# A change to a kernel

A Trainium2 kernel in Tile. Each change is traced through the code before it is run; then its result is given, and at the end why.

## The inputs

The reference program's inputs, by name, type and shape:

~~~text
x: float32 [6250, 128]
src: int32 [206250]
dst: int32 [206250]
edge_attr_128: float32 [206250, 128]
L0_gnn_W_w: float32 [128, 128]
L0_gnn_W_b: float32 [128]
L0_gnn_a_w: float32 [256, 1]
L0_gnn_a_b: float32 [1]
L1_gnn_ln_gamma: float32 [128]
L1_gnn_ln_beta: float32 [128]
L1_gnn_phi_w1: float32 [128, 128]
L1_gnn_phi_b1: float32 [128]
L1_gnn_phi_w2: float32 [128, 128]
L1_gnn_phi_b2: float32 [128]
L1_gnn_theta_w: float32 [128, 128]
L1_gnn_theta_b: float32 [128]
L2_gnn_Wl: float32 [128, 128]
L2_gnn_bl: float32 [128]
L2_gnn_Wr: float32 [128, 128]
L2_gnn_br: float32 [128]
L3_gnn_W: float32 [128, 128]
L3_gnn_att_src: float32 [1, 4, 32]
L3_gnn_att_dst: float32 [1, 4, 32]
L3_gnn_bias: float32 [128]
~~~

## The kernel

This version passes the check below. Parts that the changes do not touch are left out, as marked.

~~~python
from contextlib import ExitStack
import concourse.bass as bass
import concourse.tile as tile
from concourse import mybir
from concourse.bass import ds
from concourse.masks import make_identity
from concourse._compat import with_exitstack
F32 = mybir.dt.float32
I32 = mybir.dt.int32
BF16 = mybir.dt.bfloat16
AF = mybir.ActivationFunctionType
ALU = mybir.AluOpType
AX = mybir.AxisListType
N = 6250
D = 128
E = 206250
HEADS = 4
HD = D // HEADS
P = 128
NJ = 49
NP = P * NJ
NT = NP + P
TAIL = N - (NJ - 1) * P
J = 36
NG = -(-E // (P * J))
EP = NG * P * J
K = 4
KM = 12
CJ = 7
NC = NJ // CJ
DW = D + HEADS
EPS = 1e-5
NB = NJ + 1
W = 36
TE = EP // P
CH = -(-TE // P)
TP = CH * P
FAR = -1e30
@with_exitstack
def tile_gnn(ctx: ExitStack, tc: tile.TileContext, t: dict, out: bass.AP):
    nc = tc.nc
    x, src, dst, edge_attr = t["x"], t["src"], t["dst"], t["edge_attr_128"]
    consts = ctx.enter_context(tc.tile_pool(name="consts", bufs=1))
    keep = ctx.enter_context(tc.tile_pool(name="keep", bufs=1))
    dram = ctx.enter_context(tc.tile_pool(name="dram", bufs=1, space=bass.MemoryType.DRAM))
    X = keep.tile([P, NJ, D], F32, name="X")
    H = keep.tile([P, NJ, D], F32, name="H")
    asrc = keep.tile([P, NJ, HEADS], F32, name="asrc")
    adst = keep.tile([P, NJ, HEADS], F32, name="adst")
    amax = keep.tile([P, NJ, HEADS], F32, name="amax")
    nc.vector.memset(X[:, NJ - 1 :, :], 0.0)
    def node_rows(ap, j0, j1):
        return ap[j0 * P : j1 * P].rearrange("(j p) d -> p j d", p=P)
    nc.sync.dma_start(X[:, : NJ - 1, :], node_rows(x, 0, NJ - 1))
    nc.sync.dma_start(X[:TAIL, NJ - 1, :], x[(NJ - 1) * P :])
    top = consts.tile([P, 1], F32, name="top")
    nc.vector.memset(top, 3 * FAR)
    total = consts.tile([P, 1], F32, name="total")
    nc.vector.memset(total, 0.0)
    U = keep.tile([P, NJ, DW], F32, name="U")
    SLD = keep.tile([P, NJ, 2, NB], F32, name="SLD")
    ident = consts.tile([P, P], F32, name="ident")
    make_identity(nc, ident)
    ones = consts.tile([P, P], F32, name="ones")
    nc.vector.memset(ones, 1.0)
    eps = consts.tile([P, 1], F32, name="eps")
    nc.vector.memset(eps, EPS)
    before = consts.tile([P, P], F32, name="before")
    nc.gpsimd.affine_select(out=before, in_=ones, pattern=[[-1, P]], compare_op=ALU.is_gt,
                            fill=0.0, base=0, channel_multiplier=1)
    spare_i = consts.tile([P, 1], I32, name="spare_i")
    nc.gpsimd.iota(spare_i, pattern=[[0, 1]], base=NP, channel_multiplier=1)
    spare = consts.tile([P, 1], F32, name="spare")
    nc.vector.tensor_copy(spare, spare_i)
    node_i = consts.tile([P, NJ], I32, name="node_i")
    nc.gpsimd.iota(node_i, pattern=[[P, NJ]], base=0, channel_multiplier=1)
    pad = consts.tile([P, NJ], F32, name="pad")
    nc.vector.tensor_scalar(pad, node_i, float(N), FAR, op0=ALU.is_ge, op1=ALU.mult)
    def weight(name):
        w = consts.tile([D, D], F32, name="w_" + name)
        nc.scalar.dma_start(w, t[name])
        return w
    def row(ap, name, n=D):
        r = consts.tile([P, n], F32, name="r_" + name)
        nc.scalar.dma_start(r, bass.AP(tensor=ap.tensor, offset=ap.offset, ap=[[0, P], [1, n]]))
        return r
    w0 = weight("L0_gnn_W_w")
    b0 = row(t["L0_gnn_W_b"], "b0")
# ... lines 89 to 93 left out
    w1 = weight("L1_gnn_phi_w1")
    b1 = consts.tile([D, 1], F32, name="b1")
    nc.scalar.dma_start(b1, t["L1_gnn_phi_b1"].rearrange("(d o) -> d o", o=1))
    w2 = weight("L1_gnn_phi_w2")
    b2 = row(t["L1_gnn_phi_b2"], "b2")
# ... lines 99 to 106 left out
    w3 = consts.tile([D, D], F32, name="w3")
# ... lines 108 to 110 left out
    def tables(name, width, n):
        return [dram.tile([NT, width], F32, name=f"{name}{k}") for k in range(n)]
    t0h = dram.tile([NP, D], F32, name="t0h")
    t0p = dram.tile([NP, 1], F32, name="t0p")
    t0q = dram.tile([NP, 1], F32, name="t0q")
    t1x = dram.tile([NP, D], F32, name="t1x")
    t2x = dram.tile([NP, DW], F32, name="t2x")
    t3h = dram.tile([NP, DW], F32, name="t3h")
    t3a = dram.tile([NP, HEADS], F32, name="t3a")
    t3d = dram.tile([NP, 2 * HEADS], F32, name="t3d")
    sums = [tables("s0_", D, K), tables("s1_", D, K), tables("s2_", DW, K), tables("s3_", DW, K)]
    maxima = tables("m3_", HEADS, KM)
    edge_e = dram.tile([NG, P, J], F32, name="edge_e")
    to_src = dram.tile([NG, P, J], I32, name="to_src")
    to_dst = dram.tile([NG, P, J], I32, name="to_dst")
    zero = consts.tile([P, 10 * DW], F32, name="zero")
    nc.vector.memset(zero, 0.0)
    for layer in sums:
        for tab in layer:
# ... lines 130 to 133 left out
            )
    def of_group(ap, g):
        return ap[ds(g, 1)].rearrange("o p j -> (o p) j")
    src_g = src.rearrange("(g p j) -> g p j", p=P, j=J)
    dst_g = dst.rearrange("(g p j) -> g p j", p=P, j=J)
    attr_g = edge_attr.rearrange("(g p j) d -> g p (j d)", p=P, j=J)
    def chunk(ap, c):
        return node_rows(ap, c * CJ, (c + 1) * CJ)
    def cols(c):
        return slice(c * CJ, (c + 1) * CJ)
    def spread(col, w=D):
        return col[:, :, None].to_broadcast([P, CJ, w])
    def along(r, w=D):
        return r[:, None, :].to_broadcast([P, CJ, w])
    def centred(pool, v):
        mean = pool.tile([P, CJ], F32, name="mean")
        nc.vector.tensor_reduce(mean, v, AX.X, ALU.add)
        nc.vector.tensor_scalar_mul(mean, mean, 1.0 / D)
        d = pool.tile([P, CJ, D], F32, name="centred")
        nc.vector.tensor_sub(d, v, spread(mean))
        sq = pool.tile([P, CJ, D], F32, name="sq")
        nc.scalar.activation(sq, d, AF.Square)
        r = pool.tile([P, CJ], F32, name="rstd")
        nc.vector.tensor_reduce(r, sq, AX.X, ALU.add)
        nc.scalar.activation(r, r, AF.Sqrt, bias=eps, scale=1.0 / D)
        nc.vector.reciprocal(r, r)
        return d, r
    def norm_relu(pool, v, to):
        d, r = centred(pool, v)
        nc.vector.scalar_tensor_tensor(to, d, 0.0, spread(r), op0=ALU.max, op1=ALU.mult)
    def transposed(pool, psum, v, name):
        o = pool.tile([D, CJ, P], F32, name=name)
        for a in range(0, CJ, 4):
            n = min(4, CJ - a)
            ps = psum.tile([D, 4, P], F32, name="tr")
            for i in range(n):
                nc.tensor.transpose(ps[:, i, :], v[:, a + i, :], ident)
            nc.scalar.copy(o[:, a : a + n, :], ps[:, :n, :])
        return o
    def linear(psum, pairs, to, bias):
        for a in range(0, CJ, 4):
            n = min(4, CJ - a)
            ps = psum.tile([P, 4, D], F32, name="lin")
# ... lines 177 to 185 left out
    def summed(pool, layer, c, width):
        acc = pool.tile([P, CJ, width], F32, name="acc")
        nc.sync.dma_start(acc, chunk(layer[0], c))
        for k in range(1, len(layer)):
            part = pool.tile([P, CJ, width], F32, name="part", bufs=3)
            nc.sync.dma_start(part, chunk(layer[k], c))
            nc.vector.tensor_add(acc, acc, part)
        return acc
    def load_indices(pool, g, *which):
        got = []
        for i, ap in enumerate(which):
            v = pool.tile([P, J], I32, name=f"index{i}")
            nc.sync.dma_start(v, of_group(ap, g))
            got.append(v)
        return got
    def as_float(pool, v, name):
        f = pool.tile([P, J], F32, name=name)
        nc.vector.tensor_copy(f, v)
        return f
    def gather(to, table, idx, c):
        nc.gpsimd.indirect_dma_start(
            out=to, out_offset=None, in_=table,
            in_offset=bass.IndirectOffsetOnAxis(ap=idx[:, c : c + 1], axis=0))
    def scatter(table, idx, c, what, add=True):
        more = {"compute_op": ALU.add} if add else {}
        nc.gpsimd.indirect_dma_start(
            out=table, out_offset=bass.IndirectOffsetOnAxis(ap=idx[:, c : c + 1], axis=0),
            in_=what, in_offset=None, **more)
    def across(psum, idx_f, c0, n):
        ps = psum.tile([P, 4, P], F32, name="across")
        for i in range(n):
            nc.tensor.transpose(ps[:, i, :], idx_f[:, c0 + i : c0 + i + 1].to_broadcast([P, P]), ident)
        return ps
    def same(pool, psum, idx_f, c0, n, op=ALU.is_equal):
        ps = across(psum, idx_f, c0, n)
        s = pool.tile([P, 4, P], F32, name="same")
        nc.vector.tensor_tensor(s[:, :n, :], ps[:, :n, :],
                                idx_f[:, c0 : c0 + n, None].to_broadcast([P, n, P]), op)
        return s
    row1_i = consts.tile([P, P], I32, name="row1_i")
    nc.gpsimd.iota(row1_i, pattern=[[1, P]], base=1, channel_multiplier=0)
    row1 = consts.tile([P, P], BF16, name="row1")
    nc.vector.tensor_copy(row1, row1_i)
    flag = consts.tile([1, 1], I32, name="flag")
    with tc.tile_pool(name="s", bufs=1) as sc:
        def filled(name, shape, pattern, base=0, mult=0, dt=BF16):
            o = sc.tile(shape, dt, name=name)
            with tc.tile_pool(name="si", bufs=1) as short:
                v = short.tile(shape, I32, name="iota_i")
                nc.gpsimd.iota(v, pattern=pattern, base=base, channel_multiplier=mult)
                nc.vector.tensor_copy(o, v)
            return o
        of_block = filled("of_block", [P, NJ, W], [[1, NJ], [0, W]])
        of_slot = filled("of_slot", [P, P, W], [[1, P], [0, W]])
        block = filled("block", [P, NJ], [[1, NJ]], dt=F32)
        later = sc.tile([P, P], BF16, name="later")
# ... lines 242 to 244 left out
        up = sc.tile([P, 2 * W], BF16, name="up")
        nc.vector.memset(up[:, :W], 0.0)
        nc.vector.memset(up[:, W:], 1.0)
        own = sc.tile([NJ, NJ, W], BF16, name="own")
# ... lines 249 to 251 left out
        ones_b = sc.tile([P, P], BF16, name="ones_b")
        nc.vector.memset(ones_b, 1.0)
        tab = sc.tile([P, 4, TP], BF16, name="tab")
        t0 = sc.tile([P, NJ], F32, name="t0")
        t0_i = sc.tile([P, NJ], I32, name="t0_i")
        wrong = sc.tile([P, 1], F32, name="wrong")
        with tc.tile_pool(name="sl", bufs=1) as load, tc.tile_pool(
            name="slp", bufs=2, space=bass.MemoryType.PSUM
        ) as psum:
            full = (TE // P) * P
            rest = TE - full
            def tiles_of(name, ap, shift):
                v = load.tile([P, CH, P], I32, name=name)
# ... lines 265 to 272 left out
                f = load.tile([P, CH, P], F32, name=name + "_f")
# ... lines 274 to 280 left out
            last_i = load.tile([P, CH], I32, name="last_i")
            nc.vector.tensor_single_scalar(last_i, dst_v[:, :, P - 1], 7, op=ALU.logical_shift_right)
            last = load.tile([P, CH], F32, name="last")
            nc.vector.tensor_copy(last, last_i)
            pads = load.tile([P, CH], F32, name="pads")
            nc.vector.tensor_scalar(pads, dst_f[:, :, P - 1], float(N), 64.0, op0=ALU.is_ge, op1=ALU.mult)
            nc.vector.tensor_add(last, last, pads)
            less = load.tile([P, NJ, CH], F32, name="less")
            nc.vector.tensor_tensor(less, last[:, None, :].to_broadcast([P, NJ, CH]),
                                    block[:, :, None].to_broadcast([P, NJ, CH]), ALU.is_lt)
            n_less = load.tile([P, NJ], F32, name="n_less")
            nc.vector.tensor_reduce(n_less, less, AX.X, ALU.add)
            ps = psum.tile([P, NJ], F32, name="t0p")
# ... lines 294 to 296 left out
            val = load.tile([P, TP], I32, name="val")
            tmp = load.tile([P, TP], I32, name="tmp")
            for i, f in enumerate((src_f, dst_f)):
                for c in range(0, CH, 4):
                    n = min(4, CH - c)
                    pt = psum.tile([P, 4, P], F32, name="pt")
# ... lines 303 to 309 left out
                if i == 1:
                    far = load.tile([P, TP], BF16, name="far")
                    nc.vector.tensor_scalar(far, val, float(N), 64.0, op0=ALU.is_ge, op1=ALU.mult)
                    nc.vector.tensor_add(tab[:, 3, :], tab[:, 3, :], far)
        placed = sc.tile([P, NJ], F32, name="placed")
        with tc.tile_pool(name="sw", bufs=2) as pool, tc.tile_pool(
            name="sp", bufs=1, space=bass.MemoryType.PSUM
        ) as psum:
            for B in range(NJ):
                t = nc.values_load(t0_i[0:1, B : B + 1], engines=[mybir.EngineType.DVE],
                                   min_val=0, max_val=TP - W)
                win = pool.tile([P, 4, W], BF16, name="win")
                nc.vector.tensor_copy(win, tab[:, :, ds(t, W)])
                a = pool.tile([P, W], BF16, name="a")
                nc.vector.tensor_scalar(a, win[:, 3, :], float(B), 64.0, op0=ALU.not_equal, op1=ALU.mult)
                nc.vector.tensor_add(a, a, win[:, 2, :])
                q = pool.tile([P, NB, W], BF16, name="q")
                nc.vector.tensor_tensor(q[:, :NJ, :], of_block, a[:, None, :].to_broadcast([P, NJ, W]),
                                        ALU.is_equal)
                pc = psum.tile([NJ, W], F32, name="pc", bufs=2)
                for k in range(W):
                    nc.tensor.matmul(pc, q[:, :NJ, k], up[:, W - k : 2 * W - k], start=(k == 0), stop=(k == W - 1))
                cum = pool.tile([NJ, W], BF16, name="cum")
                nc.scalar.copy(cum, pc)
                cums = pool.tile([NJ, NJ, W], BF16, name="cums")
                nc.vector.tensor_mul(cums, own, cum[:, None, :].to_broadcast([NJ, NJ, W]))
                pick = pool.tile([P, NJ, W], BF16, name="pick")
                for b in range(0, NJ, 14):
                    n = min(14, NJ - b)
                    pr = psum.tile([P, 14, W], F32, name="pr", bufs=4)
# ... lines 340 to 342 left out
                rank = pool.tile([P, W], F32, name="rank")
# ... lines 344 to 347 left out
                slot = pool.tile([P, W], BF16, name="slot")
                nc.vector.scalar_tensor_tensor(slot, over, float(-P), rank, op0=ALU.mult, op1=ALU.add)
                f = pool.tile([P, 2, NB, W], BF16, name="f")
                for i in range(2):
                    nc.vector.tensor_mul(f[:, i], q, win[:, i, None, :].to_broadcast([P, NB, W]))
                at = pool.tile([P, P, W], BF16, name="at")
                nc.vector.tensor_tensor(at, of_slot, slot[:, None, :].to_broadcast([P, P, W]), ALU.is_equal)
                pf = psum.tile([P, 2, NB], F32, name="pf", bufs=2)
                for k in range(W):
                    nc.tensor.matmul(pf, at[:, :, k], f[:, :, :, k], start=(k == 0), stop=(k == W - 1))
                nc.scalar.copy(SLD[:, B], pf)
                has = pool.tile([P, NB], F32, name="has")
                nc.vector.tensor_single_scalar(has, SLD[:, B, 1, :], 0.0, op=ALU.is_gt)
                nc.vector.tensor_reduce(placed[:, B : B + 1], has, AX.X, ALU.add)
            both = sc.tile([P, 2], F32, name="both")
            nc.vector.tensor_reduce(both[:, 0:1], placed, AX.X, ALU.add)
            nc.vector.tensor_copy(both[:, 1:2], wrong)
            pa = psum.tile([P, 2], F32, name="pa", tag="pc", bufs=2)
# ... lines 366 to 370 left out
    def onehot(to, A, B, b, field):
        nc.vector.tensor_scalar(to, row1, SLD[:, B, field, b : b + 1], None, op0=ALU.is_equal)
    def bins_of(A):
        return [(B, A) for B in range(NJ)] + [(A, NJ)]
    def gather_mean(Y, to):
        with tc.tile_pool(name="gm1", bufs=1) as once, tc.tile_pool(name="gm", bufs=3) as pool, tc.tile_pool(
            name="gmp", bufs=3, space=bass.MemoryType.PSUM
        ) as psum:
            hi = once.tile([P, NJ, D + 1], BF16, name="hi")
            mid = once.tile([P, NJ, D], BF16, name="mid")
            lo = once.tile([P, NJ, D], BF16, name="lo")
            nc.vector.memset(hi[:, :, D:], 1.0)
            for c in range(NC):
                r = pool.tile([P, CJ, D], F32, name="r")
                nc.vector.tensor_copy(hi[:, cols(c), :D], Y[:, cols(c), :])
                nc.vector.tensor_sub(r, Y[:, cols(c), :], hi[:, cols(c), :D])
                nc.vector.tensor_copy(mid[:, cols(c), :], r)
                nc.vector.tensor_sub(r, r, mid[:, cols(c), :])
                nc.vector.tensor_copy(lo[:, cols(c), :], r)
            for A in range(NJ):
                pu = psum.tile([P, D + 1], F32, name="pu", bufs=2)
                bins = bins_of(A)
                for g in range(0, NB, 4):
                    some = bins[g : g + 4]
                    n = len(some)
                    so = pool.tile([P, 4, P], BF16, name="so")
                    do = pool.tile([P, 4, P], BF16, name="do")
                    pn = psum.tile([P, 4, P], F32, name="pn", bufs=4)
                    for i, (B, b) in enumerate(some):
                        nc.vector.tensor_scalar(so[:, i, :], row1, SLD[:, B, 0, b : b + 1], None, op0=ALU.is_equal)
                        nc.vector.tensor_scalar(do[:, i, :], row1, SLD[:, B, 1, b : b + 1], None, op0=ALU.is_equal)
                    for i in range(n):
                        nc.tensor.matmul(pn[:, i, :], do[:, i, :], so[:, i, :], start=True, stop=True)
                    many = pool.tile([P, 4, P], BF16, name="many")
                    nc.scalar.copy(many[:, :n, :], pn[:, :n, :])
                    for i, (B, b) in enumerate(some):
                        first, last = g + i == 0, g + i == NB - 1
                        nc.tensor.matmul(pu, many[:, i, :], hi[:, B, :], start=first, stop=False)
                        nc.tensor.matmul(pu[:, :D], many[:, i, :], mid[:, B, :], start=False, stop=False)
                        nc.tensor.matmul(pu[:, :D], many[:, i, :], lo[:, B, :], start=False, stop=last)
                nc.scalar.copy(to[:, A, : D + 1], pu)
    def layers(fast):
        with tc.tile_pool(name="n0", bufs=2) as pool, tc.tile_pool(
            name="n0p", bufs=2, space=bass.MemoryType.PSUM
        ) as psum:
            ps = psum.tile([D, D], F32, name="w3ps", bufs=1)
            nc.tensor.transpose(ps, w3r, ident)
            nc.scalar.copy(w3, ps)
            for c in range(NC):
                y = pool.tile([P, CJ, D], F32, name="y")
                norm_relu(pool, X[:, cols(c), :], y)
                yT = transposed(pool, psum, y, "yT")
                h = pool.tile([P, CJ, D], F32, name="h")
                linear(psum, [(yT, w0)], h, b0)
                nc.sync.dma_start(chunk(t0h, c), h)
                for r, table in ((a0s, t0p), (a0d, t0q)):
                    pr = pool.tile([P, CJ, D], F32, name="prod")
                    nc.vector.tensor_mul(pr, h, along(r))
                    v = pool.tile([P, CJ], F32, name="val")
# ... lines 430 to 435 left out
        with tc.tile_pool(name="e0", bufs=2) as pool, tc.tile_pool(
            name="e0p", bufs=4, space=bass.MemoryType.PSUM
        ) as psum:
            with tc.For_i(0, NG, 1) as g:
                si, di = load_indices(pool, g, src_g, dst_g)
                pe = pool.tile([P, J], F32, name="pe")
                qe = pool.tile([P, J], F32, name="qe")
# ... lines 443 to 445 left out
                for v, where, name in ((si, to_src, "s"), (di, to_dst, "d")):
                    f = as_float(pool, v, "f" + name)
                    count = pool.tile([P, J], F32, name="count" + name)
# ... lines 449 to 453 left out
                    move = pool.tile([P, J], F32, name="move" + name)
# ... lines 455 to 457 left out
                    to = pool.tile([P, J], I32, name="to" + name)
                    nc.vector.tensor_copy(to, move)
                    nc.sync.dma_start(of_group(where, g), to)
                e = pool.tile([P, J], F32, name="e")
# ... lines 462 to 464 left out
                m = pool.tile([P, 1], F32, name="m")
                nc.vector.tensor_reduce(m, e, AX.X, ALU.max)
                nc.vector.tensor_max(top, top, m)
        with tc.tile_pool(name="g0", bufs=1) as pool, tc.tile_pool(
            name="g0p", bufs=1, space=bass.MemoryType.PSUM
        ) as psum:
            ps = psum.tile([P, P], F32, name="topT")
# ... lines 472 to 474 left out
        with tc.tile_pool(name="f0", bufs=2) as pool, tc.tile_pool(
            name="f0p", bufs=3, space=bass.MemoryType.PSUM
        ) as psum:
            with tc.For_i(0, NG, 1) as g:
                si, di, to = load_indices(pool, g, src_g, dst_g, to_src)
                w = pool.tile([P, J], F32, name="w")
# ... lines 481 to 483 left out
                z = pool.tile([P, 1], F32, name="z")
                nc.vector.tensor_reduce(z, w, AX.X, ALU.add)
                nc.vector.tensor_add(total, total, z)
                for c in range(0, J, 4):
                    hd = pool.tile([P, 4, D], F32, name="hd", bufs=5)
# ... lines 489 to 491 left out
                    s = pool.tile([P, 4, P], F32, name="weighted")
# ... lines 493 to 495 left out
                    po = psum.tile([P, 4, D], F32, name="po")
                    for i in range(4):
                        nc.tensor.matmul(po[:, i, :], s[:, i, :], hd[:, i, :], start=True, stop=True)
                    o = pool.tile([P, 4, D], F32, name="o", bufs=3)
# ... lines 500 to 502 left out
        with tc.tile_pool(name="n1", bufs=2) as pool, tc.tile_pool(
            name="n1p", bufs=1, space=bass.MemoryType.PSUM
        ) as psum:
            ps = psum.tile([P, 1], F32, name="all")
            nc.tensor.matmul(ps, ones, total, start=True, stop=True)
            nc.vector.reciprocal(total, ps)
            for c in range(NC):
# ... lines 510 to 512 left out
                y = pool.tile([P, CJ, D], F32, name="y")
# ... lines 514 to 519 left out
                nc.sync.dma_start(chunk(t1x, c), n)
        with tc.tile_pool(name="e1", bufs=2) as pool, tc.tile_pool(
            name="e1p", bufs=1, space=bass.MemoryType.PSUM
        ) as psum:
            with tc.For_i(0, NG, 1) as g:
                si, di, to = load_indices(pool, g, src_g, dst_g, to_src)
                f = as_float(pool, si, "f")
                for c in range(0, J, 4):
                    ea = pool.tile([P, 4, D], F32, name="ea", bufs=4)
                    nc.sync.dma_start(ea, of_group(attr_g, g)[:, c * D : (c + 4) * D])
                    xs = pool.tile([P, 4, D], F32, name="xs", bufs=4)
                    xd = pool.tile([P, 4, D], F32, name="xd", bufs=5)
                    for i in range(4):
                        gather(xs[:, i, :], t1x, si, c + i)
                        gather(xd[:, i, :], t1x, di, c + i)
                    nc.vector.tensor_add(ea, ea, xs)
                    nc.vector.tensor_add(ea, ea, xd)
                    pT = psum.tile([D, 4, P], F32, name="pT", bufs=2)
                    for i in range(4):
                        nc.tensor.transpose(pT[:, i, :], ea[:, i, :], ident)
                    sT = pool.tile([D, 4, P], F32, name="sT")
                    nc.scalar.activation(sT, pT, AF.Silu)
                    ph = psum.tile([D, 4, P], F32, name="ph")
                    nc.tensor.matmul(ph, w1, sT, start=True, stop=True)
                    hT = pool.tile([D, 4, P], F32, name="hT")
                    nc.scalar.activation(hT, ph, AF.Silu, bias=b1)
                    pt = psum.tile([P, 4, D], F32, name="pt", bufs=2)
                    for i in range(4):
                        nc.tensor.matmul(pt[:, i, :], hT[:, i, :], w2, start=True, stop=True)
                    msg = pool.tile([P, 4, D], F32, name="msg")
                    nc.vector.tensor_add(msg, pt, b2[:, None, :].to_broadcast([P, 4, D]))
                    nc.vector.tensor_mul(msg, msg, xd)
                    s = same(pool, psum, f, c, 4)
                    po = psum.tile([P, 4, D], F32, name="po", bufs=2)
                    for i in range(4):
                        nc.tensor.matmul(po[:, i, :], s[:, i, :], msg[:, i, :], start=True, stop=True)
                    o = pool.tile([P, 4, D], F32, name="o", bufs=3)
                    nc.scalar.copy(o, po)
                    for i in range(4):
                        scatter(sums[1][(c + i) % K], to, c + i, o[:, i, :])
        with tc.tile_pool(name="n2", bufs=2) as pool, tc.tile_pool(
            name="n2p", bufs=2, space=bass.MemoryType.PSUM
        ) as psum:
            for c in range(NC):
                acc = summed(pool, sums[1], c, D)
# ... lines 565 to 567 left out
                o = pool.tile([P, CJ, D], F32, name="o")
# ... lines 569 to 573 left out
                if not fast:
                    yo = pool.tile([P, CJ, DW], F32, name="yo")
# ... lines 576 to 578 left out
        if fast:
            gather_mean(H, U)
        else:
            with tc.tile_pool(name="e2", bufs=2) as pool, tc.tile_pool(
                name="e2p", bufs=3, space=bass.MemoryType.PSUM
            ) as psum:
                with tc.For_i(0, NG, 1) as g:
                    si, di, to = load_indices(pool, g, src_g, dst_g, to_src)
                    f = as_float(pool, si, "f")
                    for c in range(0, J, 3):
                        xd = pool.tile([P, 3, DW], F32, name="xd", bufs=5)
# ... lines 590 to 592 left out
                        po = psum.tile([P, 3, DW], F32, name="po")
                        for i in range(3):
                            nc.tensor.matmul(po[:, i, :], s[:, i, :], xd[:, i, :], start=True, stop=True)
                        o = pool.tile([P, 3, DW], F32, name="o", bufs=3)
# ... lines 597 to 599 left out
        with tc.tile_pool(name="n3", bufs=2) as pool, tc.tile_pool(
            name="n3p", bufs=2, space=bass.MemoryType.PSUM
        ) as psum:
            for c in range(NC):
                acc = U[:, cols(c), :DW] if fast else summed(pool, sums[2], c, DW)
                deg = pool.tile([P, CJ], F32, name="deg")
                nc.vector.tensor_scalar_max(deg, acc[:, :, D], 1.0)
                nc.vector.reciprocal(deg, deg)
                mean = pool.tile([P, CJ, D], F32, name="agg")
# ... lines 609 to 611 left out
                o = pool.tile([P, CJ, D], F32, name="o")
                linear(psum, [(xT, wl), (mT, wr)], o, bl)
                nc.vector.tensor_scalar_max(o, o, 0.0)
                sq = pool.tile([P, CJ, D], F32, name="sq")
                nc.scalar.activation(sq, o, AF.Square)
                nr = pool.tile([P, CJ], F32, name="nr")
# ... lines 618 to 624 left out
                y = pool.tile([P, CJ, D], F32, name="y")
# ... lines 626 to 629 left out
                for r, to in ((att_s, asrc), (att_d, adst)):
                    pr = pool.tile([P, CJ, D], F32, name="prod")
# ... lines 632 to 634 left out
                ho = pool.tile([P, CJ, DW], F32, name="ho")
# ... lines 636 to 642 left out
        with tc.tile_pool(name="e3", bufs=2) as pool, tc.tile_pool(
            name="e3p", bufs=3, space=bass.MemoryType.PSUM
        ) as psum:
            with tc.For_i(0, NG, 1) as g:
                si, di, to = load_indices(pool, g, src_g, dst_g, to_dst)
                f = as_float(pool, di, "f")
                for c in range(0, J, 4):
                    av = pool.tile([P, 4, HEADS], F32, name="av", bufs=5)
                    cur = pool.tile([P, 4, HEADS], F32, name="cur", bufs=5)
# ... lines 652 to 656 left out
                    out_of = pool.tile([P, 4, P], F32, name="out_of")
# ... lines 658 to 660 left out
                    for i in range(4):
                        pa = psum.tile([P, HEADS, P], F32, name="pa")
                        for h in range(HEADS):
                            nc.tensor.transpose(pa[:, h, :], av[:, i, h : h + 1].to_broadcast([P, P]), ident)
                        b = pool.tile([P, HEADS, P], F32, name="b")
                        nc.vector.tensor_add(b, pa, out_of[:, i, None, :].to_broadcast([P, HEADS, P]))
                        m = pool.tile([P, HEADS], F32, name="m", bufs=4)
                        nc.vector.tensor_reduce(m, b, AX.X, ALU.max)
                        new = pool.tile([P, HEADS], F32, name="new", bufs=6)
                        nc.vector.tensor_max(new, m, cur[:, i, :])
                        scatter(maxima[(c + i) % KM], to, c + i, new, add=False)
        with tc.tile_pool(name="m3", bufs=3) as pool:
            def leaky(v):
                nc.vector.scalar_tensor_tensor(v, v, 0.2, v, op0=ALU.mult, op1=ALU.max)
            nc.vector.tensor_copy(amax, asrc)
            for tab in maxima:
                part = pool.tile([P, NJ, HEADS], F32, name="part")
# ... lines 678 to 681 left out
            both = pool.tile([P, NJ, 2 * HEADS], F32, name="both", bufs=1)
# ... lines 683 to 685 left out
        with tc.tile_pool(name="f3", bufs=2) as pool, tc.tile_pool(
            name="f3p", bufs=3, space=bass.MemoryType.PSUM
        ) as psum:
            with tc.For_i(0, NG, 1) as g:
                si, di, to = load_indices(pool, g, src_g, dst_g, to_dst)
                f = as_float(pool, di, "f")
                for c in range(0, J, 3):
                    hs = pool.tile([P, 3, DW], F32, name="hs", bufs=5)
                    ad = pool.tile([P, 3, 2 * HEADS], F32, name="ad", bufs=5)
# ... lines 695 to 697 left out
                    al = pool.tile([P, 3, HEADS], F32, name="al")
# ... lines 699 to 709 left out
                    po = psum.tile([P, 3, DW], F32, name="po")
                    for i in range(3):
                        nc.tensor.matmul(po[:, i, :], s[:, i, :], hs[:, i, :], start=True, stop=True)
                    o = pool.tile([P, 3, DW], F32, name="o", bufs=3)
# ... lines 714 to 716 left out
        with tc.tile_pool(name="n4", bufs=2) as pool:
            for c in range(NC):
                acc = summed(pool, sums[3], c, DW)
                al = pool.tile([P, CJ, HEADS], F32, name="al")
# ... lines 721 to 724 left out
                den = pool.tile([P, CJ, HEADS], F32, name="den")
                nc.vector.tensor_add(den, acc[:, :, D:], al)
                nc.vector.reciprocal(den, den)
                o = pool.tile([P, CJ, D], F32, name="o")
                def heads(v):
                    return v.rearrange("p j (h o) -> p j h o", h=HEADS)
                def per_head(v):
                    return v[:, :, :, None].to_broadcast([P, CJ, HEADS, HD])
# ... lines 733 to 745 left out
_INS = [
# ... lines 747 to 751 left out
def kernel(**inputs):
# ... lines 753 to 757 left out
    for name in _INS:
# ... lines 759 to 765 left out
        args[name] = nc.dram_tensor(f"in_{name}_dram", a.shape, mybir.dt.from_np(a.dtype),
                                    kind="ExternalInput").ap()
    out = nc.dram_tensor("out_0_dram", (N, D), F32, kind="ExternalOutput").ap()
# ... lines 769 to 773 left out
~~~

## The check

Each version is built for the chip and then run in the instruction-level simulator with its race detector on. The run must end, and the outputs must be finite and agree with the reference within bounds. A version can fail by a data race, a semaphore race, a deadlock, NaN or inf, wrong values, a read of memory that it has not written, or a refusal by the build. The simulator fills memory that was never written with NaN and refuses most reads of bytes that still belong to an earlier tile. Tile gives a tile its slot at its first write; tiles of one tag take their slots in the order in which the code first writes them, while other ready work may be reordered; a deadlock over slots is found when the kernel is built.

## Change 1, to the kernel above

~~~diff
--- before.py
+++ after.py
@@ -57,7 +57,7 @@
     nc.vector.memset(top, 3 * FAR)
     total = consts.tile([P, 1], F32, name="total")
     nc.vector.memset(total, 0.0)
-    U = keep.tile([P, NJ, DW], F32, name="U")
+    EID = keep.tile([P, NJ, NB], I32, name="EID")
     SLD = keep.tile([P, NJ, 2, NB], F32, name="SLD")
     ident = consts.tile([P, P], F32, name="ident")
     make_identity(nc, ident)
@@ -120,12 +120,14 @@
     t3d = dram.tile([NP, 2 * HEADS], F32, name="t3d")
     sums = [tables("s0_", D, K), tables("s1_", D, K), tables("s2_", DW, K), tables("s3_", DW, K)]
     maxima = tables("m3_", HEADS, KM)
+    sf = dram.tile([NP, DW], F32, name="sf")
+    rowA = dram.tile([NJ, 2, NB, P], BF16, name="rowA")
     edge_e = dram.tile([NG, P, J], F32, name="edge_e")
     to_src = dram.tile([NG, P, J], I32, name="to_src")
     to_dst = dram.tile([NG, P, J], I32, name="to_dst")
     zero = consts.tile([P, 10 * DW], F32, name="zero")
     nc.vector.memset(zero, 0.0)
-    for layer in sums:
+    def clear(layer):
         for tab in layer:
             w = tab.shape[1]
             nc.scalar.dma_start(
@@ -185,7 +187,7 @@
                                      bias[:, None, :].to_broadcast([P, n, D]))
     def summed(pool, layer, c, width):
         acc = pool.tile([P, CJ, width], F32, name="acc")
-        nc.sync.dma_start(acc, chunk(layer[0], c))
+        nc.sync.dma_start(acc, chunk(layer[0], c)[:, :, :width])
         for k in range(1, len(layer)):
             part = pool.tile([P, CJ, width], F32, name="part", bufs=3)
             nc.sync.dma_start(part, chunk(layer[k], c))
@@ -226,6 +228,12 @@
     nc.gpsimd.iota(row1_i, pattern=[[1, P]], base=1, channel_multiplier=0)
     row1 = consts.tile([P, P], BF16, name="row1")
     nc.vector.tensor_copy(row1, row1_i)
+    row1_f = consts.tile([P, P], F32, name="row1_f")
+    nc.vector.tensor_copy(row1_f, row1_i)
+    node1_i = consts.tile([P, 1], I32, name="node1_i")
+    nc.gpsimd.iota(node1_i, pattern=[[0, 1]], base=1, channel_multiplier=1)
+    node1 = consts.tile([P, 1], F32, name="node1")
+    nc.vector.tensor_copy(node1, node1_i)
     flag = consts.tile([1, 1], I32, name="flag")
     with tc.tile_pool(name="s", bufs=1) as sc:
         def filled(name, shape, pattern, base=0, mult=0, dt=BF16):
@@ -237,6 +245,11 @@
             return o
         of_block = filled("of_block", [P, NJ, W], [[1, NJ], [0, W]])
         of_slot = filled("of_slot", [P, P, W], [[1, P], [0, W]])
+        of_tile = filled("of_tile", [P, NB, W], [[0, NB], [1, W]], base=1)
+        edge = sc.tile([P, 1], F32, name="edge")
+        edge_i = sc.tile([P, 1], I32, name="edge_i")
+        nc.gpsimd.iota(edge_i, pattern=[[0, 1]], base=0, channel_multiplier=1)
+        nc.vector.tensor_copy(edge, edge_i)
         block = filled("block", [P, NJ], [[1, NJ]], dt=F32)
         later = sc.tile([P, P], BF16, name="later")
         nc.vector.memset(later, -1.0)
@@ -254,6 +267,7 @@
         tab = sc.tile([P, 4, TP], BF16, name="tab")
         t0 = sc.tile([P, NJ], F32, name="t0")
         t0_i = sc.tile([P, NJ], I32, name="t0_i")
+        base = sc.tile([P, NJ], F32, name="base")
         wrong = sc.tile([P, 1], F32, name="wrong")
         with tc.tile_pool(name="sl", bufs=1) as load, tc.tile_pool(
             name="slp", bufs=2, space=bass.MemoryType.PSUM
@@ -294,6 +308,7 @@
             nc.tensor.matmul(ps, ones, n_less, start=True, stop=True)
             nc.vector.tensor_scalar_min(t0, ps, float(TP - W))
             nc.vector.tensor_copy(t0_i, t0)
+            nc.vector.tensor_scalar(base, t0, 1.0, float(P), op0=ALU.subtract, op1=ALU.mult)
             val = load.tile([P, TP], I32, name="val")
             tmp = load.tile([P, TP], I32, name="tmp")
             for i, f in enumerate((src_f, dst_f)):
@@ -347,15 +362,29 @@
                 nc.vector.tensor_sub(q[:, B, :], q[:, B, :], over)
                 slot = pool.tile([P, W], BF16, name="slot")
                 nc.vector.scalar_tensor_tensor(slot, over, float(-P), rank, op0=ALU.mult, op1=ALU.add)
-                f = pool.tile([P, 2, NB, W], BF16, name="f")
+                f = pool.tile([P, 4, NB, W], BF16, name="f")
                 for i in range(2):
                     nc.vector.tensor_mul(f[:, i], q, win[:, i, None, :].to_broadcast([P, NB, W]))
+                nc.gpsimd.tensor_tensor(f[:, 2], q, of_tile, ALU.mult)
+                nc.scalar.activation(f[:, 3], q, AF.Copy, scale=edge)
                 at = pool.tile([P, P, W], BF16, name="at")
                 nc.vector.tensor_tensor(at, of_slot, slot[:, None, :].to_broadcast([P, P, W]), ALU.is_equal)
-                pf = psum.tile([P, 2, NB], F32, name="pf", bufs=2)
+                pf = psum.tile([P, 4, NB], F32, name="pf", bufs=1)
                 for k in range(W):
                     nc.tensor.matmul(pf, at[:, :, k], f[:, :, :, k], start=(k == 0), stop=(k == W - 1))
-                nc.scalar.copy(SLD[:, B], pf)
+                got = pool.tile([P, 4, NB], F32, name="got")
+                nc.scalar.copy(got, pf)
+                nc.vector.tensor_copy(SLD[:, B], got[:, :2])
+                e = pool.tile([P, NB], F32, name="e")
+                nc.vector.scalar_tensor_tensor(e, got[:, 2], float(P), got[:, 3], op0=ALU.mult, op1=ALU.add)
+                nc.vector.tensor_scalar(EID[:, B], e, base[:, B : B + 1], 0.0, op0=ALU.add, op1=ALU.max)
+                pg = psum.tile([2 * NB, P], F32, name="pg", bufs=1)
+                nc.tensor.transpose(pg, got[:, :2].rearrange("p f b -> p (f b)"), ident)
+                gr = pool.tile([2 * NB, P], BF16, name="gr")
+                nc.scalar.copy(gr, pg)
+                for i in range(2):
+                    nc.sync.dma_start(rowA[:, i, B, :], gr[i * NB : i * NB + NJ])
+                    nc.sync.dma_start(rowA[B, i, NJ : NJ + 1, :], gr[i * NB + NJ : (i + 1) * NB])
                 has = pool.tile([P, NB], F32, name="has")
                 nc.vector.tensor_single_scalar(has, SLD[:, B, 1, :], 0.0, op=ALU.is_gt)
                 nc.vector.tensor_reduce(placed[:, B : B + 1], has, AX.X, ALU.add)
@@ -368,25 +397,80 @@
             nc.vector.tensor_single_scalar(both[:, 1:2], pa[:, 1:2], 0.0, op=ALU.is_equal)
             nc.vector.tensor_mul(flag, both[0:1, 0:1], both[0:1, 1:2])
     good = nc.values_load(flag[0:1, 0:1], min_val=0, max_val=1)
-    def onehot(to, A, B, b, field):
-        nc.vector.tensor_scalar(to, row1, SLD[:, B, field, b : b + 1], None, op0=ALU.is_equal)
+    def parts(pool, Y, T):
+        for c in range(NC):
+            r = pool.tile([P, CJ, D], F32, name="r")
+            nc.vector.tensor_copy(T[:, 0, cols(c), :D], Y[:, cols(c), :])
+            nc.vector.tensor_sub(r, Y[:, cols(c), :], T[:, 0, cols(c), :D])
+            nc.vector.tensor_copy(T[:, 1, cols(c), :D], r)
+            nc.vector.tensor_sub(r, r, T[:, 1, cols(c), :D])
+            nc.vector.tensor_copy(T[:, 2, cols(c), :D], r)
+    def ends(pool, rows, b0, n, fields):
+        o = pool.tile([P, len(fields), n, P], BF16, name="ends", bufs=3)
+        for i, f in enumerate(fields):
+            r = rows[f, b0 : b0 + n, :]
+            nc.sync.dma_start(o[:, i], bass.AP(tensor=r.tensor, offset=r.offset, ap=[[0, P], [1, n * P]]))
+        nc.vector.tensor_scalar(o, o, node1, None, op0=ALU.is_equal)
+        return o
     def bins_of(A):
         return [(B, A) for B in range(NJ)] + [(A, NJ)]
+    def edge_mlp(Y, to):
+        with tc.tile_pool(name="em1", bufs=1) as once, tc.tile_pool(name="em", bufs=2) as pool, tc.tile_pool(
+            name="emp", bufs=2, space=bass.MemoryType.PSUM
+        ) as psum:
+            T = once.tile([P, 3, NJ, D], BF16, name="T")
+            with tc.tile_pool(name="em2", bufs=2) as short:
+                parts(short, Y, T)
+            for A in range(NJ):
+                pu = psum.tile([P, D], F32, name="pu", bufs=1)
+                bins = bins_of(A)
+                for g in range(0, NB, 4):
+                    some = bins[g : g + 4]
+                    n = len(some)
+                    ea = pool.tile([P, 4, D], F32, name="ea", bufs=6)
+                    for i, (B, b) in enumerate(some):
+                        gather(ea[:, i, :], edge_attr, EID[:, B], b)
+                    ob = ends(pool, rowA[A], g, n, (0, 1))
+                    pd = psum.tile([P, 4, D], F32, name="pd")
+                    for i, (B, b) in enumerate(some):
+                        for k in range(3):
+                            nc.tensor.matmul(pd[:, i, :], ob[:, 1, i, :], T[:, k, B, :], start=(k == 0), stop=(k == 2))
+                    xd = pool.tile([P, 4, D], F32, name="xd", bufs=3)
+                    nc.scalar.copy(xd[:, :n, :], pd[:, :n, :])
+                    nc.vector.tensor_add(ea[:, :n, :], ea[:, :n, :], xd[:, :n, :])
+                    pT = psum.tile([D, 4, P], F32, name="pT")
+                    for k in range(3):
+                        nc.tensor.matmul(pT[:, :n, :], T[:, k, A, :], ob[:, 0], start=(k == 0), stop=False)
+                    for i in range(n):
+                        nc.tensor.matmul(pT[:, i, :], ea[:, i, :], ident, start=False, stop=(i == n - 1))
+                    sT = pool.tile([D, 4, P], F32, name="sT")
+                    nc.scalar.activation(sT[:, :n, :], pT[:, :n, :], AF.Silu)
+                    ph = psum.tile([D, 4, P], F32, name="ph", bufs=1)
+                    nc.tensor.matmul(ph[:, :n, :], w1, sT[:, :n, :], start=True, stop=True)
+                    hT = pool.tile([D, 4, P], F32, name="hT")
+                    nc.scalar.activation(hT[:, :n, :], ph[:, :n, :], AF.Silu, bias=b1)
+                    pt = psum.tile([P, 4, D], F32, name="pt")
+                    for i in range(n):
+                        nc.tensor.matmul(pt[:, i, :], hT[:, i, :], w2, start=True, stop=True)
+                    msg = pool.tile([P, 4, D], F32, name="msg")
+                    nc.vector.tensor_add(msg[:, :n, :], pt[:, :n, :], b2[:, None, :].to_broadcast([P, n, D]))
+                    nc.vector.tensor_mul(msg[:, :n, :], msg[:, :n, :], xd[:, :n, :])
+                    s = pool.tile([P, 4, P], F32, name="at")
+                    for i, (B, b) in enumerate(some):
+                        nc.vector.tensor_scalar(s[:, i, :], row1_f, SLD[:, B, 0, b : b + 1], None, op0=ALU.is_equal)
+                    for i in range(n):
+                        nc.tensor.matmul(pu, s[:, i, :], msg[:, i, :], start=(g + i == 0), stop=(g + i == NB - 1))
+                o = pool.tile([P, D], F32, name="o")
+                nc.scalar.copy(o, pu)
+                nc.sync.dma_start(to[A * P : (A + 1) * P, :D], o)
     def gather_mean(Y, to):
         with tc.tile_pool(name="gm1", bufs=1) as once, tc.tile_pool(name="gm", bufs=3) as pool, tc.tile_pool(
             name="gmp", bufs=3, space=bass.MemoryType.PSUM
         ) as psum:
-            hi = once.tile([P, NJ, D + 1], BF16, name="hi")
-            mid = once.tile([P, NJ, D], BF16, name="mid")
-            lo = once.tile([P, NJ, D], BF16, name="lo")
-            nc.vector.memset(hi[:, :, D:], 1.0)
-            for c in range(NC):
-                r = pool.tile([P, CJ, D], F32, name="r")
-                nc.vector.tensor_copy(hi[:, cols(c), :D], Y[:, cols(c), :])
-                nc.vector.tensor_sub(r, Y[:, cols(c), :], hi[:, cols(c), :D])
-                nc.vector.tensor_copy(mid[:, cols(c), :], r)
-                nc.vector.tensor_sub(r, r, mid[:, cols(c), :])
-                nc.vector.tensor_copy(lo[:, cols(c), :], r)
+            T = once.tile([P, 3, NJ, D + 1], BF16, name="T")
+            nc.vector.memset(T[:, :, :, D:], 0.0)
+            nc.vector.memset(T[:, 0, :, D:], 1.0)
+            parts(pool, Y, T)
             for A in range(NJ):
                 pu = psum.tile([P, D + 1], F32, name="pu", bufs=2)
                 bins = bins_of(A)
@@ -405,11 +489,16 @@
                     nc.scalar.copy(many[:, :n, :], pn[:, :n, :])
                     for i, (B, b) in enumerate(some):
                         first, last = g + i == 0, g + i == NB - 1
-                        nc.tensor.matmul(pu, many[:, i, :], hi[:, B, :], start=first, stop=False)
-                        nc.tensor.matmul(pu[:, :D], many[:, i, :], mid[:, B, :], start=False, stop=False)
-                        nc.tensor.matmul(pu[:, :D], many[:, i, :], lo[:, B, :], start=False, stop=last)
-                nc.scalar.copy(to[:, A, : D + 1], pu)
+                        for k in range(3):
+                            nc.tensor.matmul(pu, many[:, i, :], T[:, k, B, :], start=first and k == 0,
+                                             stop=last and k == 2)
+                o = pool.tile([P, D + 1], F32, name="o")
+                nc.scalar.copy(o, pu)
+                nc.sync.dma_start(to[A * P : (A + 1) * P, : D + 1], o)
     def layers(fast):
+        for i, layer in enumerate(sums):
+            if not fast or i in (0, 3):
+                clear(layer)
         with tc.tile_pool(name="n0", bufs=2) as pool, tc.tile_pool(
             name="n0p", bufs=2, space=bass.MemoryType.PSUM
         ) as psum:
@@ -517,51 +606,55 @@
                 nc.vector.tensor_mul(d, d, spread(r))
                 nc.vector.tensor_mul(d, d, along(gamma))
                 nc.vector.tensor_add(n, d, along(beta))
-                nc.sync.dma_start(chunk(t1x, c), n)
-        with tc.tile_pool(name="e1", bufs=2) as pool, tc.tile_pool(
-            name="e1p", bufs=1, space=bass.MemoryType.PSUM
-        ) as psum:
-            with tc.For_i(0, NG, 1) as g:
-                si, di, to = load_indices(pool, g, src_g, dst_g, to_src)
-                f = as_float(pool, si, "f")
-                for c in range(0, J, 4):
-                    ea = pool.tile([P, 4, D], F32, name="ea", bufs=4)
-                    nc.sync.dma_start(ea, of_group(attr_g, g)[:, c * D : (c + 4) * D])
-                    xs = pool.tile([P, 4, D], F32, name="xs", bufs=4)
-                    xd = pool.tile([P, 4, D], F32, name="xd", bufs=5)
-                    for i in range(4):
-                        gather(xs[:, i, :], t1x, si, c + i)
-                        gather(xd[:, i, :], t1x, di, c + i)
-                    nc.vector.tensor_add(ea, ea, xs)
-                    nc.vector.tensor_add(ea, ea, xd)
-                    pT = psum.tile([D, 4, P], F32, name="pT", bufs=2)
-                    for i in range(4):
-                        nc.tensor.transpose(pT[:, i, :], ea[:, i, :], ident)
-                    sT = pool.tile([D, 4, P], F32, name="sT")
-                    nc.scalar.activation(sT, pT, AF.Silu)
-                    ph = psum.tile([D, 4, P], F32, name="ph")
-                    nc.tensor.matmul(ph, w1, sT, start=True, stop=True)
-                    hT = pool.tile([D, 4, P], F32, name="hT")
-                    nc.scalar.activation(hT, ph, AF.Silu, bias=b1)
-                    pt = psum.tile([P, 4, D], F32, name="pt", bufs=2)
-                    for i in range(4):
-                        nc.tensor.matmul(pt[:, i, :], hT[:, i, :], w2, start=True, stop=True)
-                    msg = pool.tile([P, 4, D], F32, name="msg")
-                    nc.vector.tensor_add(msg, pt, b2[:, None, :].to_broadcast([P, 4, D]))
-                    nc.vector.tensor_mul(msg, msg, xd)
-                    s = same(pool, psum, f, c, 4)
-                    po = psum.tile([P, 4, D], F32, name="po", bufs=2)
-                    for i in range(4):
-                        nc.tensor.matmul(po[:, i, :], s[:, i, :], msg[:, i, :], start=True, stop=True)
-                    o = pool.tile([P, 4, D], F32, name="o", bufs=3)
-                    nc.scalar.copy(o, po)
-                    for i in range(4):
-                        scatter(sums[1][(c + i) % K], to, c + i, o[:, i, :])
+                if not fast:
+                    nc.sync.dma_start(chunk(t1x, c), n)
+        if fast:
+            edge_mlp(H, sf)
+        else:
+            with tc.tile_pool(name="e1", bufs=2) as pool, tc.tile_pool(
+                name="e1p", bufs=1, space=bass.MemoryType.PSUM
+            ) as psum:
+                with tc.For_i(0, NG, 1) as g:
+                    si, di, to = load_indices(pool, g, src_g, dst_g, to_src)
+                    f = as_float(pool, si, "f")
+                    for c in range(0, J, 4):
+                        ea = pool.tile([P, 4, D], F32, name="ea", bufs=4)
+                        nc.sync.dma_start(ea, of_group(attr_g, g)[:, c * D : (c + 4) * D])
+                        xs = pool.tile([P, 4, D], F32, name="xs", bufs=4)
+                        xd = pool.tile([P, 4, D], F32, name="xd", bufs=5)
+                        for i in range(4):
+                            gather(xs[:, i, :], t1x, si, c + i)
+                            gather(xd[:, i, :], t1x, di, c + i)
+                        nc.vector.tensor_add(ea, ea, xs)
+                        nc.vector.tensor_add(ea, ea, xd)
+                        pT = psum.tile([D, 4, P], F32, name="pT", bufs=2)
+                        for i in range(4):
+                            nc.tensor.transpose(pT[:, i, :], ea[:, i, :], ident)
+                        sT = pool.tile([D, 4, P], F32, name="sT")
+                        nc.scalar.activation(sT, pT, AF.Silu)
+                        ph = psum.tile([D, 4, P], F32, name="ph")
+                        nc.tensor.matmul(ph, w1, sT, start=True, stop=True)
+                        hT = pool.tile([D, 4, P], F32, name="hT")
+                        nc.scalar.activation(hT, ph, AF.Silu, bias=b1)
+                        pt = psum.tile([P, 4, D], F32, name="pt", bufs=2)
+                        for i in range(4):
+                            nc.tensor.matmul(pt[:, i, :], hT[:, i, :], w2, start=True, stop=True)
+                        msg = pool.tile([P, 4, D], F32, name="msg")
+                        nc.vector.tensor_add(msg, pt, b2[:, None, :].to_broadcast([P, 4, D]))
+                        nc.vector.tensor_mul(msg, msg, xd)
+                        s = same(pool, psum, f, c, 4)
+                        po = psum.tile([P, 4, D], F32, name="po", bufs=2)
+                        for i in range(4):
+                            nc.tensor.matmul(po[:, i, :], s[:, i, :], msg[:, i, :], start=True, stop=True)
+                        o = pool.tile([P, 4, D], F32, name="o", bufs=3)
+                        nc.scalar.copy(o, po)
+                        for i in range(4):
+                            scatter(sums[1][(c + i) % K], to, c + i, o[:, i, :])
         with tc.tile_pool(name="n2", bufs=2) as pool, tc.tile_pool(
             name="n2p", bufs=2, space=bass.MemoryType.PSUM
         ) as psum:
             for c in range(NC):
-                acc = summed(pool, sums[1], c, D)
+                acc = summed(pool, [sf] if fast else sums[1], c, D)
                 nc.vector.tensor_add(acc, acc, H[:, cols(c), :])
                 nc.scalar.activation(acc, acc, AF.Silu)
                 aT = transposed(pool, psum, acc, "aT")
@@ -577,7 +670,7 @@
                     nc.vector.memset(yo[:, :, D:], 1.0)
                     nc.sync.dma_start(chunk(t2x, c), yo)
         if fast:
-            gather_mean(H, U)
+            gather_mean(H, sf)
         else:
             with tc.tile_pool(name="e2", bufs=2) as pool, tc.tile_pool(
                 name="e2p", bufs=3, space=bass.MemoryType.PSUM
@@ -601,7 +694,7 @@
             name="n3p", bufs=2, space=bass.MemoryType.PSUM
         ) as psum:
             for c in range(NC):
-                acc = U[:, cols(c), :DW] if fast else summed(pool, sums[2], c, DW)
+                acc = summed(pool, [sf], c, D + 1) if fast else summed(pool, sums[2], c, DW)
                 deg = pool.tile([P, CJ], F32, name="deg")
                 nc.vector.tensor_scalar_max(deg, acc[:, :, D], 1.0)
                 nc.vector.reciprocal(deg, deg)
~~~

### Trace

1. Hunks in order.
 - `U` becomes `EID` [P,49,50] I32. New DRAM tiles are `sf` [6272,132] and `rowA` [49,2,50,128] BF16.
 - The clearing loop becomes `clear(layer)`, called from `layers`; `summed` slices its first load.
 - New constants: `row1_f`, `node1`, `of_tile`, `edge`, `base`.
 - Bin loop: `f` goes from 2 to 4 fields and `pf` from 2 to 4. New are `got`, `e`, `pg`, `gr`, the `EID` write and four DMAs into `rowA`; `pf` drops to `bufs=1`.
 - `onehot` goes; `parts`, `ends`, `edge_mlp` come. `gather_mean` uses one `T` and writes DRAM.
 - `layers(fast)`: `edge_mlp(H, sf)` or the old e1 loop; n2 and n3 read `sf`.

2. PSUM in pool `sp`: `pc` 2, `pr` 4, `pf` 1, `pg` 1, and `pa` shares tag `pc`: 8 banks. `pf` is 4*50*4 = 800 bytes, one bank. In `emp`: `pu` 1, `pd` 2, `pT` 2, `ph` 1, `pt` 2: 8 banks. Both are exactly full.

3. Does SBUF fit during the bin loop?
 - Keep: X and H 50176, three head tiles 2352, EID 9800, SLD 19600 = 81928.
 - Pool `s`: 3528+9216+3600+13312+3528 plus about 2000 of small tiles, near 35150 (TP = 13*128 = 1664).
 - Pool `sw`, per buffer: f 14400, at 9216, q 3600, cums and pick 7056, got 800, about 1600 small, near 36660; doubled 73320.
 - Consts: zero 5280, ident/ones/before 1536, row1 family 1280, printed weights and rows 3104, small tiles near 700, and at most about 8192 if each of the 16 hidden weight lines made a 512-byte tile: near 20100.
 - The sum is about 210500 against about 208 KiB. Freed U pays 16072; additions are about 21400, so growth is near 5.4 KB. It fits narrowly; hidden small tiles leave some doubt.

4. Is the edge number right? TE = 207360/128 = 1620 tiles. For window position k and partition j, `f[:, 2]` carries k+1 and `f[:, 3]` carries j, both exact in BF16 (at most 36 and 127). Each occupied slot has one edge, so `e` = (k+1)*128 + j, and `base` = (t0-1)*128 gives (t0+k)*128 + j. For k=0, j=5, t0=0: 133-128 = 5. The last window's numbers stay under 2^24, exact in FP32. The tile layout inside `tiles_of` is partly left out; `dst_v[:, :, P - 1]` as the last edge of a tile agrees with it.

5. What does an empty slot gather? There `e` is 0, so EID = max(base, 0). B=0 with t0=0 gives -128, clamped to 0. Tiles ending in pads get +64 in `last`, so at most 1611 tiles count as less, and base is at most 1610*128 = 206080 < 206250. Every index lies inside the attribute table, and `attr_g` already needs EP rows.

6. Is `rowA` complete, and in `bins_of` order? `gr` partition i*50+b holds field i of bin (B,b). `rowA[:, i, B, :]` takes b=0..48, so row A at position B is bin (B,A). `rowA[B, i, NJ : NJ + 1, :]` is bin (B,49), matching `(A, NJ)`. B=0, 24 and 48 between them fill positions 0, 24 and 48 for every A, and position 49 for their own A. All 49*2*50 rows are written before the loop ends. A source starting at partition 50 is a DMA operand, not a compute-engine one.

7. Does the read in `ends` carry the dependency and the right bytes? It is built from `r.tensor` and `r.offset` of the same DRAM tile, so it names the written storage. [n,128] for one field is contiguous, so `[[0, P], [1, n * P]]` reads exactly n rows. The destination [P,n,P] against [P,n*P] has the same element order; the old `ea` load has that pairing too. The last group, g=48, has n=2 and allocates the smaller tile under the same tag.

8. One-hots: `node1` on partition p is p+1 and stored locals are 1..128, with 0 for empty, so an empty slot gives a zero column. `pd`: lhsT `ob[:, 1, i, :]` [node, slot] with `T[:, k, B, :]` gives [slot, D] of the destination block B. `pT`: lhsT `T[:, k, A, :]` with `ob[:, 0]` gives [D, slot] of the source block. `s` from field 0 returns messages to source rows A. For bin (A,49) both ends are in A, which position 49 treats so.

9. Can the PSUM flags lose a sum? `pT` has one start over all n*128 columns; the later six or seven matmuls have `start=False`. By the Trainium skill's PSUM page, a matmul without the first flag adds where the bit is set, which the start set across all those columns. On the chip, `stop` on the last only is harmless: the page records `last_mm` as without effect on hardware. In `pd`, the start for i=1 clears the bank's bits, but group i=0 has finished its three by then. Could scheduling interleave them while `T` is still being split? The pairs touch one bank of one tensor on TensorE, which Tile holds in queue order. `pu` stays open alone in its own bank.

10. Slots: `ea` has 6, `ends` 3, `xd` 3. `xd` is held until `msg` multiplies by it, within its own group. `pu` at one buffer is released by `nc.scalar.copy(o, pu)` before the next A writes it. `pf` and `pg` at one buffer are each evacuated by ScalarE with no later write needed first. No cycle appears.

11. Unwritten bytes: for n=2, every read of `ea`, `xd`, `sT`, `hT`, `msg` is `[:, :n, :]` or indexed below n. `T` in `gather_mean` has column D zeroed in all parts, then 1 in part 0, so the count is 1+0+0. `sf` columns 0..127 are written for all 49 blocks before n2 reads width 128; columns 0..128 are written again before n3 reads width 129. Column 129 on is never read. Rewriting `sf` after the n2 loads is a tracked DRAM dependency.

12. Cleared tables: fast uses scatter sums 0 and 3 only, and clears both before f0 and f3. The slow path clears all four. `t1x` and `t2x` are skipped only where nothing reads them. Nothing printed still uses `U` or `onehot`.

13. Does `H` hold what `t1x` held? The line defining `n` in n1 is left out. n2 adds `H` straight after, so n1 must have filled it; `n` being its slice is the reading that fits.

14. Operand legality. GpSimd multiplies two SBUF BF16 tiles, no PSUM. The ScalarE Copy takes a [P,1] scale pointer, which the ScalarE page allows as a per-partition operand. The `EID` write mixes a pointer and an immediate. VectorE adds have at most one PSUM input: `pd` is first copied to `xd`. Three BF16 parts hold about 24 bits, so the split is near FP32.

15. Weighing: no certain fault was met. The riskiest new access is the `EID` gather, closed by `base` with its max at 0 and the pad offset in `last`. Remaining doubts are the few KB of SBUF margin and the unseen definition of `n`. The forecast is a pass.

Verdict before the run: it passes the check (chance of passing: 76 in 100).

### Result

The version passed the check. It also gave the right result on a Trainium2 chip.

## Why change 1 passed

A near version produced NaN or inf:

~~~text
NonfiniteError: sf_176 has 2688 nan elements, 2.272727272727273%
~~~

From that version to this one:

~~~diff
--- before.py
+++ after.py
@@ -695,5 +695,5 @@
         ) as psum:
             for c in range(NC):
-                acc = summed(pool, [sf] if fast else sums[2], c, DW)
+                acc = summed(pool, [sf], c, D + 1) if fast else summed(pool, sums[2], c, DW)
                 deg = pool.tile([P, CJ], F32, name="deg")
                 nc.vector.tensor_scalar_max(deg, acc[:, :, D], 1.0)
~~~

The easiest place to break was the reuse of `sf`. It is `[NP, DW]`, 132 columns, but `gather_mean` stores only `to[A * P : (A + 1) * P, : D + 1]`, 129 columns, and `edge_mlp` stores `:D`. Columns 129 to 131 have no writer. The version is kept right by `summed(pool, [sf], c, D + 1)` together with the slice `chunk(layer[0], c)[:, :, :width]`: n3 loads columns 0 to 128, and `acc[:, :, D]`, the count, is column 128.

The near version differs only in asking for `DW` there, so the load takes three unwritten columns. Its message fits exactly. One chunk is CJ * P = 896 rows, 896 * 3 = 2688 NaN elements, and 2688 of 896 * 132 = 118272 is 2.2727 percent. The deciding rule comes from the check: memory never written holds NaN. The message shows that loading it is enough to fail; of the printed n3 lines, the one that indexes `acc` beyond its first D columns takes only column 128.

The other large risk, the `EID` gather, holds through `op1=ALU.max` with 0.0 and a largest `base` of (1611 - 1) * 128 = 206080, below E.

The trace in hindsight. The forecast was right. Step 11 decided it: it gives widths 128 and 129 and says "Column 129 on is never read", which is exactly what the near version breaks. Step 15 ranked the `EID` gather as riskiest instead; step 5 closes that soundly.

One step has a false count. Step 9: "the later six or seven matmuls" is wrong; after the start there are two more of the `T` products plus n adds, so six for n = 4 and four for n = 2. The conclusion on the flags stands.

The pass settles the narrow SBUF fit of step 3, which estimated hidden tiles, and step 13's guess that `n` in n1 is a slice of `H`, at least in its values. Step 4 leaned on the left-out part of `tiles_of`.

To carry over. When a DRAM table that is only partly written in its columns takes the place of another table or tile, compare the columns each producer stores with the width each load asks for, because a loaded column that no one wrote fails the check.
